# A change to a kernel

A Trainium2 kernel in raw Bass. Each change is traced through the code before it is run; then its result is given, and at the end why.

## The inputs

From the reference program:

~~~python
kernel_name = 'mk_flamingo_gated_d1_seqx_r4_f0c29f'
~~~

The reference program's inputs, by name, type and shape:

~~~text
x: float32 [64, 128, 512]
ctx_2048: float32 [64, 128, 512]
g_xattn: float32 [1]
g_ffn: float32 [1]
L0_xattn_Wh: float32 [4, 128, 128]
L0_xattn_wg_w: float32 [512, 512]
L0_xattn_wo_w: float32 [512, 512]
L0_xattn_gn_gamma: float32 [512]
L0_xattn_gn_beta: float32 [512]
L0_ffn_gate_w: float32 [1408, 512]
L0_ffn_up_w: float32 [1408, 512]
L0_ffn_down_w: float32 [512, 1408]
L0_ffn_gate_s: float32 [1408]
L0_ffn_up_s: float32 [1408]
L0_ffn_down_s: float32 [512]
~~~

## The kernel

This version passes the check below. Parts that the changes do not touch are left out, as marked.

~~~python
import numpy as np
import concourse.bass as bass
from concourse import mybir
from contextlib import ExitStack
B, S, D, H, HD, NI = 64, 128, 512, 4, 128, 11
INTER = NI * 128
NG = B // 4
# ... lines 8 to 21 stand in the diff
        self.engine, self.s, self.seen = engine, s, {}
    def wait_ge(self, name, value):
        if self.seen.get(name, 0) < value:
            self.seen[name] = value
# ... lines 26 to 31 stand in the diff
        p.wait_ge("h", 11 * g + j + 1)
    else:
        p.wait_ge("oe", 4 * g + j - 11 + 1)
def gated_layer(nc, x, ctx_t, wh, wh_t, wg, wo, gate_t, up_t, down_t, cols, rows, decay, eye, out):
# ... lines 36 to 40 left out
    with stack:
        def sb(name, shape, dt=f32):
            return stack.enter_context(nc.sbuf_tensor(name, shape, dt))
        def f(ap):
            return ap.bitcast(f32)
        gate = sb("gate", [128, 4, INTER], f32r)
        up = sb("up", [128, 4, INTER], f32r)
        xreg = sb("xreg", [128, NI * 512], f32r)
        wgs = [xreg[:, 2048 * i:2048 * i + 2048].rearrange("p (k n) -> p k n", k=4) for i in range(2)]
        gs_ = [xreg[:, 4096 + 512 * i:4608 + 512 * i].rearrange("p (h n) -> p h n", h=4) for i in range(2)]
        g4 = [xreg[:, 4096 + 512 * i:4608 + 512 * i] for i in range(2)]
        misc = sb("misc", [128, 1216])
        acc = misc[:, 0:512].rearrange("p (h n) -> p h n", h=4)
# ... lines 54 to 59 stand in the diff
        reg = sb("reg", [128, 84 * 256], f32r)
        def part(kib, n, **dims):
            v = reg[:, 256 * kib:256 * kib + n * int(np.prod(list(dims.values())))]
            names = list(dims)
# ... lines 64 to 67 left out
        ct = [[part(52 + 16 * b + 8 * i, 512, h=4) for i in range(2)] for b in range(2)]
# ... lines 69 to 72 left out
        hid = [part(22 * i, 512, i=NI) for i in range(2)]
# ... lines 74 to 77 left out
        wyt = [sb(f"wyt{i}", [128, 4, 256], f32r) for i in range(2)]
        vs_first = [part(4 + 4 * i, 512, b=2) for i in range(2)]
        wyt_first = [part(2 * i, 128, k=4) for i in range(2)]
        xr = sb("xr", [128, 8, 512])
        xn = sb("xn", [128, 2, 512])
        tmp = sb("tmp", [128, 4, 512])
        raw = sb("raw", [128, 4, 512])
        colsb = sb("colsb", [128, 2 * NI + 2])
        rowsb = sb("rowsb", [128, 3, 512])
        ident = sb("ident", [128, 128])
        tg = sb("tg", [128, 2])
        st = sb("st", [128, 4, 6])
        mv = sb("mv", [128, 8, 2])
        rs = sb("rs", [128, 8])
        st2 = sb("st2", [128, 4, 6])
        mv2 = sb("mv2", [128, 8, 2])
        rs2 = sb("rs2", [128, 8])
        low = sb("low", [128, 24])
        lowm = sb("lowm", [128, 1])
        ones = sb("ones", [128, 1])
        nhalf = sb("nhalf", [128, 1])
        flag = sb("flag", [1, 1], i32)
        gamma, beta, ds = rowsb[:, 0, :], rowsb[:, 1, :], rowsb[:, 2, :]
        yb = tmp[:, 3, :]
# ... lines 102 to 105 left out
        pyb = stack.enter_context(nc.psum_tensor("pyb", [128, 512], f32))
        pz = [po[:, i, :, :].rearrange("p a n -> p (a n)") for i in range(2)]
        v_s = nc.dram_tensor("v_scratch", [128, B, D], f32, kind="Internal").ap()
        w_s = nc.dram_tensor("w_scratch", [128, B, D], f32, kind="Internal").ap()
# ... lines 110 to 117 stand in the diff
        down_flat = down_t.rearrange("(p a) n -> p (a n)", p=128)
        wo_v = wo.rearrange("(k p) n -> p k n", p=128)
        chunks = ([(gate_t[128 * k:128 * k + 128, :], gate_s[128 * k:128 * k + 128, :], gate[:, k, :]) for k in range(4)]
                  + [(up_t[128 * k:128 * k + 128, :], up_s[128 * k:128 * k + 128, :], up[:, k, :]) for k in range(4)]
# ... lines 122 to 134 left out
        def py(t):
            if t in (1, 3):
                return banks[0]
            return ptb[:, :, :].rearrange("p k n -> p (k n)") if t % 2 else pyb[:, :]
        def vs_of(p):
            return vs_first if p == 1 else vs_later
        def wyt_of(t):
            if t in (1, 3):
                return wyt_first
            return [w[:, :, 128 * (t % 2):128 * (t % 2) + 128] for w in wyt]
        def wo_from(k):
            return xr[:, 4 + k, :] if k < 3 else stg[:, 0:512]
        def x2_pair(q, i):
            return x2t[i][:, :, 256 * (q % 2):256 * (q % 2) + 256]
# ... lines 149 to 151 left out
        def _(e):
            p = Program(e, s)
            def x_load(q):
# ... lines 155 to 157 left out
                if q >= 4:
                    p.wait_ge("xn", 2 * q - 6)
                e.dma_start(xr[:, 2 * q % 8:2 * q % 8 + 2, :], x_v[:, 2 * q:2 * q + 2, :]).then_inc(s[f"xl{q % 4}"], 16)
            def ct_load(g, hp):
                if g == 1:
                    p.wait_ge(*(("ctlf", 2) if hp == 0 else ("ctlo", ctl(0, 3))))
                elif g:
                    p.wait_ge("ctlo", ctl(g - 1, 2 * hp + 1))
                e.dma_start(raw[:, 2 * hp:2 * hp + 2, :],
                            ct_v[:, 2 * hp:2 * hp + 2, 512 * g:512 * g + 512]).then_inc(s[f"ct{hp}"], 16)
            def v_store(t):
                p.wait_ge("vev", t + 1)
                e.dma_start(v_s[:, t, :], tmp[:, 2 + t % 2, :]).then_inc(s[f"vst{t % 2}"], 16)
            def w_store(t):
                p.wait_ge("wev", t + 1)
                e.dma_start(w_s[:, t, :], tmp[:, t % 2, :]).then_inc(s[f"wst{t % 2}"], 16)
            def low_load(c, half):
                n = 2 * c + half
                p.wait_ge("low", n)
# ... lines 177 to 183 stand in the diff
                p.wait_ge("vst0", 16 * (q + 1))
                p.wait_ge("vst1", 16 * (q + 1))
                e.dma_start(raw[:, 0:2, :], v_s[:, 2 * q:2 * q + 2, :]).then_inc(s["vld"], 16)
            def w_load(t):
                if t >= 6:
                    p.wait_ge("wyb", t - 5)
                elif t >= 2:
                    p.wait_ge("tbw", t - 1)
                else:
                    p.wait_ge("ctlo", ctl(NG - 1, 3))
# ... lines 194 to 221 stand in the diff
            e.dma_start(xr[:, 6, :].rearrange("p (h n) -> p h n", h=4), wh_t.rearrange("h e d -> e h d")).then_inc(s["whr"], 16)
            x_load(1)
            ct_load(0, 1)
            e.dma_start(xr[:, 7, :].rearrange("p (h n) -> p h n", h=4), wh.rearrange("h d e -> d h e")).then_inc(s["whr2"], 16)
            ct_load(0, 0)
            x_load(2)
            e.dma_start(tmp[:, :, :], wg.rearrange("(k p) n -> p k n", p=128)).then_inc(s["wgr"], 16)
# ... lines 229 to 231 left out
            for g in range(NG):
# ... lines 233 to 236 left out
                if g < 12:
                    src, dst, _ = chunks[g]
                    e.dma_start(dst, src).then_inc(s[f"scr{g}"], 16)
                if 1 <= g <= 8:
                    p.wait_ge(f"scr{g - 1}", 16)
                    _, src, dst = chunks[g - 1]
                    e.dma_start(f(dst), src).then_inc(s[f"wld{g - 1}"], 16)
                w_store(0 if g == 0 else 4 * g - (1 if more else 2))
                if not more:
                    v_load(0)
                    v_store(4 * g)
                    v_store(4 * g + 1)
                    p.wait_ge("xn", 63)
                    e.dma_start(xr[:, 4:7, :], wo_v[:, 0:3, :]).then_inc(s["wor"], 16)
                    v_store(4 * g + 2)
                    w_load(0)
                    v_load(1)
                    v_store(4 * g + 3)
                    w_load(1)
                    x_again(0)
# ... lines 257 to 277 left out
                if g == NG - 2:
                    p.wait_ge("xn", 60)
                    e.dma_start(xr[:, 3, :], decay).then_inc(s["dec"], 16)
# ... lines 281 to 283 left out
            x_again(1)
            v_load(2)
            w_store(LATE)
            w_store(LATE + 1)
            w_store(LATE + 2)
            w_load(2)
            w_load(3)
# ... lines 291 to 296 stand in the diff
            p.wait_ge("v", B)
# ... lines 298 to 341 stand in the diff
            p = Program(e, s)
            def xt_hi(t):
                p.wait_ge("tbx", t + 1)
                e.copy(xt_to(t, 0), bank_x(t)).then_inc(s["tbxh"])
            def z_hi(n):
                p.wait_ge("z", n + 1)
                e.copy(zt[:, 0, n % 4, :], pz[n % 2]).then_inc(s["zhi"])
            def ct_first(h):
                p.wait_ge(f"ct{h // 2}", 16)
                e.copy(ct[0][0][:, h, :], raw[:, h, :]).then_inc(s["cthf"])
            def wg_hi(k):
                p.wait_ge("wgr", 16)
                e.copy(wgs[0][:, k, :], tmp[:, k, :]).then_inc(s["wghi"])
            def v_out(t):
                p.wait_ge("v", t + 1)
                if t >= 2:
                    p.wait_ge(f"vst{t % 2}", 16 * (t // 2))
                else:
                    p.wait_ge("wglo", 3 + t)
                e.copy(tmp[:, 2 + t % 2, :].rearrange("p (h n) -> p h n", h=4), ps[t % 2][:, :, 0, :]).then_inc(s["vev"])
            def w_out(t):
                p.wait_ge("w", t + 1)
                if t >= 2:
                    p.wait_ge(f"wst{t % 2}", 16 * (t // 2))
                else:
                    p.wait_ge("wglo", t + 1)
                e.activation(tmp[:, t % 2, :], pw(t), ACT.Relu).then_inc(s["wev"])
            def v_hi(q):
                p.wait_ge("vld", 16 * (q + 1))
                if q == 0:
                    p.wait_ge("v", B - 4)
                elif q == 1:
                    p.wait_ge("w", LATE)
                else:
                    p.wait_ge("o", 1 if q == 2 else q)
                e.copy(vs_of(q)[0], raw[:, 0:2, :]).then_inc(s["vhi"])
            def wo_hi(k):
                p.wait_ge("wor" if k < 3 else "wor3", 16)
                p.wait_ge("v", B - 4)
                e.copy(wos[0][k], wo_from(k)).then_inc(s["wohi"])
            def wy_hi(t):
# ... lines 383 to 385 left out
                elif t:
                    p.wait_ge("wo", {2: 1, 3: 2}.get(t, t))
                e.copy(wyt_of(t)[0][:, :, :], bank_y(t)).then_inc(s["tbwh"])
            def x2_hi(t):
# ... lines 390 to 402 stand in the diff
            def silu(g, j):
                m, n = 11 * g + j, 15 * g + j
                p.wait_ge("gm", m + 1)
                if m >= 3:
                    p.wait_ge("hlo", m - 2)
# ... lines 408 to 410 left out
                e.activation(tmp[:, m % 3, :], banks[2 * (n % 2)], ACT.Silu, scale=colsb[:, j:j + 1]).then_inc(s["si"])
# ... lines 412 to 414 left out
            e.copy(g4[0], pz[0]).then_inc(s["Ghi"])
# ... lines 416 to 418 left out
            e.copy(whs[:, 0, :, :], xr[:, 7, :].rearrange("p (h n) -> p h n", h=4)).then_inc(s["whhi"])
            ct_first(0)
            ct_first(1)
            for g in range(NG):
# ... lines 423 to 441 left out
                if not more:
                    v_out(4 * g + 2)
                    v_hi(0)
# ... lines 445 to 460 left out
            e.activation(tg[:, :], colsb[:, 2 * NI:2 * NI + 2], ACT.Tanh).then_inc(s["tg"])
            v_hi(1)
# ... lines 463 to 469 left out
            v_hi(2)
            x2_hi(0)
            x2_hi(1)
            w_out(LATE + 3)
# ... lines 474 to 499 stand in the diff
        def _(e):
            p = Program(e, s)
            def stats(t):
                if t:
                    p.wait_ge(f"xl{t // 2 % 4}", 16 * (t // 8 + 1))
                else:
                    p.wait_ge("xf", 16)
                e.bn_stats(st[:, t % 4, :], xr[:, t % 8, :]).then_inc(s["st"])
                p.wait_ge("st", t + 1)
                e.bn_aggr(mv[:, t % 8, :], st[:, t % 4, :]).then_inc(s["mv"])
            def norm(t):
# ... lines 511 to 514 left out
                e.tensor_scalar(xn[:, t % 2, :], xr[:, t % 8, :], mv[:, t % 8, 0:1], rs[:, t % 8:t % 8 + 1],
                                ALU.subtract, ALU.mult).then_inc(s["xn"])
            def xt_lo(t):
                p.wait_ge("tbxh", t + 1)
                e.tensor_tensor(xt_to(t, 1), bank_x(t), f(xt_to(t, 0)), ALU.subtract).then_inc(s["tbxe"])
            def z_lo(n):
                p.wait_ge("zhi", n + 1)
                e.tensor_tensor(zt[:, 1, n % 4, :], pz[n % 2], f(zt[:, 0, n % 4, :]), ALU.subtract).then_inc(s["zlo"])
            def ct_first(h):
                p.wait_ge("cthf", h + 1)
                e.tensor_tensor(ct[0][1][:, h, :], raw[:, h, :], f(ct[0][0][:, h, :]), ALU.subtract).then_inc(s["ctlf"])
            def wg_lo(k):
                p.wait_ge("wghi", k + 1)
                e.tensor_tensor(wgs[1][:, k, :], tmp[:, k, :], f(wgs[0][:, k, :]), ALU.subtract).then_inc(s["wglo"])
            def v_acc(t):
                p.wait_ge("vev", t + 1)
                if t:
                    p.wait_ge("acc", t)
                    e.tensor_tensor(acc, acc, ps[t % 2][:, :, 1, :], ALU.add).then_inc(s["acc"])
                else:
                    e.tensor_copy(acc, ps[0][:, :, 1, :]).then_inc(s["acc"])
            def low_bits(c, half):
                n = 2 * c + half
                if c < 8:
                    src = chunks[c][2][:, 704 * half:704 * half + 704].bitcast(u32)
                    p.wait_ge(f"wld{c}", 16)
                else:
                    src = stg[:, :].bitcast(u32)
                    p.wait_ge("lowld", 16 * (n - 15))
                e.tensor_scalar(stg[:, :].bitcast(u32), src, 0xFFF, None, ALU.bitwise_and).then_inc(s["and"])
                p.wait_ge("and", n + 1)
                e.tensor_reduce(low[:, n:n + 1], stg[:, :].bitcast(i32), AX.X, ALU.max).then_inc(s["low"])
            def v_lo(q):
                p.wait_ge("vhi", q + 1)
                e.tensor_tensor(vs_of(q)[1], raw[:, 0:2, :], f(vs_of(q)[0]), ALU.subtract).then_inc(s["vlo"])
            def wo_lo(k):
                p.wait_ge("wohi", k + 1)
                p.wait_ge("v", B)
                e.tensor_tensor(wos[1][k], wo_from(k), f(wos[0][k]), ALU.subtract).then_inc(s["wolo"])
            def halves(ap):
                return ap.rearrange("p (a n) -> p a n", a=2)
            def y_stats(t):
                p.wait_ge("o", t // 2 + 1)
                e.bn_stats(st[:, t % 4, :], po[:, :, t % 2, :]).then_inc(s["st"])
                p.wait_ge("st", B + t + 1)
                e.bn_aggr(mv[:, t % 8, :], st[:, t % 4, :]).then_inc(s["mv"])
            yb_read = [("vst1", 16 * (B // 2))]
            def y_to(t):
                return yb if t < 4 else tbuf[:, t % 2, :]
            def y_scaled(t):
                p.wait_ge("mv", B + t + 1)
                p.wait_ge("rows", 16)
                if t < 4:
                    p.wait_ge(*yb_read[0])
                    yb_read[0] = ("wy", t + 1)
# ... lines 570 to 579 stand in the diff
                p.wait_ge("y1", t + 1)
                p.wait_ge("rs", B + t + 1)
                e.scalar_tensor_tensor(y_to(t), y_to(t), rs[:, t % 8:t % 8 + 1], beta, ALU.mult, ALU.add).then_inc(s["y2"])
                p.wait_ge("y2", t + 1)
                p.wait_ge(f"wl{t % 2}", 16 * (t // 2 + 1))
                e.tensor_tensor(raw[:, 2 + t % 2, :], raw[:, 2 + t % 2, :], y_to(t), ALU.mult).then_inc(s["wy"])
            def wy_lo(t):
                p.wait_ge("tbwh", t + 1)
                e.tensor_tensor(wyt_of(t)[1][:, :, :], bank_y(t), f(wyt_of(t)[0][:, :, :]), ALU.subtract).then_inc(s["tbwe"])
# ... lines 589 to 605 stand in the diff
                p.wait_ge("rs2", t + 1)
                p.wait_ge("mv2", t + 1)
                p.wait_ge("x1", t + 1)
                if t >= 6:
# ... lines 610 to 639 stand in the diff
                p.wait_ge("ds", 1)
                p.wait_ge(*yb_read[0])
# ... lines 642 to 649 stand in the diff
            stats(2)
            norm(1)
            stats(3)
# ... lines 653 to 657 left out
            e.tensor_tensor(g4[1], pz[0], f(g4[0]), ALU.subtract).then_inc(s["Glo"])
# ... lines 659 to 661 left out
            e.tensor_tensor(whs[:, 1, :, :], xr[:, 7, :].rearrange("p (h n) -> p h n", h=4), f(whs[:, 0, :, :]),
                            ALU.subtract).then_inc(s["whlo"])
# ... lines 664 to 666 left out
            for g in range(NG):
# ... lines 668 to 691 left out
                if not more:
                    v_acc(4 * g + 2)
                    v_lo(0)
# ... lines 695 to 720 left out
            p.wait_ge("xn", B)
            e.tensor_tensor(xr[:, 7, :].rearrange("p (h n) -> p h n", h=4), acc,
                            xr[:, 3, :].rearrange("p (h n) -> p h n", h=4), ALU.mult).then_inc(s["ad"])
            p.wait_ge("ad", 1)
            e.scalar_tensor_tensor(xr[:, 7, :], xr[:, 7, :], -1.0, xr[:, 7, :], ALU.mult, ALU.max).then_inc(s["ad"])
            p.wait_ge("ad", 2)
            e.tensor_scalar(a_sb[0][:, :], xr[:, 7, :], 1.0, None, ALU.max).then_inc(s["ahi"])
            p.wait_ge("ahi", 1)
            e.scalar_tensor_tensor(a_sb[1][:, :], xr[:, 7, :], 1.0, f(a_sb[0][:, :]), ALU.max,
                                   ALU.subtract).then_inc(s["alo"])
            p.wait_ge("lows", 1)
            e.tensor_copy(flag[:, :], ptb[0:1, 0, 0:1]).then_inc(s["flag"])
            wo_lo(0)
            wo_lo(1)
            v_lo(1)
            y_stats(0)
            y_stats(1)
            y_scaled(0)
            y_second(0)
            y_scaled(1)
            wo_lo(2)
            wo_lo(3)
            y_second(1)
            wy_lo(0)
            y_stats(2)
            y_stats(3)
            y_scaled(2)
            wy_lo(1)
            y_second(2)
            x1(0)
            y_scaled(3)
            wy_lo(2)
            y_second(3)
            stats2(0)
            x1(1)
            wy_lo(3)
            norm2(0)
            stats2(1)
            x1(2)
            norm2(1)
            stats2(2)
            x2_lo(0)
            x1(3)
            norm2(2)
            stats2(3)
            x2_lo(1)
            norm2(3)
            v_lo(2)
            x2_lo(2)
            x2_lo(3)
# ... lines 771 to 829 stand in the diff
            p = Program(e, s)
            powers = [0]
            def power(dst, var, eps, name):
                e.tensor_scalar(dst, var, eps, None, ALU.add).then_inc(s["eps"])
                powers[0] += 1
                p.wait_ge("eps", powers[0])
                e.tensor_tensor(dst, dst, nhalf[:, :], ALU.pow).then_inc(s[name])
# ... lines 837 to 839 left out
            def y_rstd(t):
                p.wait_ge("mv", B + t + 1)
                power(rs[:, t % 8:t % 8 + 1], mv[:, t % 8, 1:2], 1e-3, "rs")
            def rstd2(t):
                p.wait_ge("mv2", t + 1)
                power(rs2[:, t % 8:t % 8 + 1], mv2[:, t % 8, 1:2], 1e-5, "rs2")
            def ct_split(g, h):
                p.wait_ge(f"ct{h // 2}", 16 * (g + 1))
                if g >= 2:
                    p.wait_ge("v", 4 * g - 4)
                hi, lo = ct[g % 2][0][:, h, :], ct[g % 2][1][:, h, :]
# ... lines 851 to 856 stand in the diff
            rstd(0)
            rstd(1)
            rstd(2)
# ... lines 860 to 879 left out
            y_rstd(0)
            y_rstd(1)
            y_rstd(2)
            y_rstd(3)
            rstd2(0)
# ... lines 885 to 900 stand in the diff
            def three(dst, lhs, rhs, k, n):
                for i, (a, b) in enumerate(((0, 0), (0, 1), (1, 0))):
                    last = e.matmul(dst, lhs[a], rhs[b], start=(k == 0 and i == 0), stop=(k == n - 1 and i == 2))
                return last
            def four(bank, src):
                for k in range(4):
                    last = e.transpose(bank[:, k, :], src[:, 128 * k:128 * k + 128], ident[:, :])
                return last
            def xt(t):
                p.wait_ge("xn", t + 1)
# ... lines 911 to 913 left out
                four(bank_x(t), xn[:, t % 2, :]).then_inc(s["tbx"])
# ... lines 915 to 921 left out
            def v(t, half):
# ... lines 923 to 931 left out
                for h in (2 * half, 2 * half + 1):
                    for n, (i, q) in enumerate(((0, 0), (1, 0), (0, 1))):
                        last = e.matmul(ps[t % 2][:, h, :, :], ct[g % 2][i][:, h, 128 * b:128 * b + 128],
# ... lines 935 to 937 left out
            def w(t):
# ... lines 939 to 945 left out
                for k in range(4):
                    if t == 0:
                        p.wait_ge("wglo", k + 1)
                    last = three(pw(t), [q[:, k, 128 * (t % 4):128 * (t % 4) + 128] for q in xnt[t // 4 % 2]],
# ... lines 950 to 956 stand in the diff
                for h in range(4):
                    last = three(po[:, h // 2, :, 128 * (h % 2):128 * (h % 2) + 128], [a[:, h, :] for a in a_parts],
                                 [b[:, :, 128 * h:128 * h + 128] for b in vs_of(q)], 0, 1)
                last.then_inc(s["o"])
            def wy_t(t):
                p.wait_ge("wy", t + 1)
# ... lines 963 to 967 left out
                if t in (2, 3):
                    p.wait_ge("tbwe", t - 1)
                four(bank_y(t), raw[:, 2 + t % 2, :]).then_inc(s["tbw"])
            def x2_t(t):
                p.wait_ge("xn2", t + 1)
                if t < 2:
                    p.wait_ge("tbwe", t + 3)
                else:
                    p.wait_ge("tb2e", t - 1)
# ... lines 977 to 983 stand in the diff
                    last = three(py(t), [q[:, k, :] for q in wyt_of(t)], [q[k] for q in wos], k, 4)
                if 3 in ks:
                    last.then_inc(s["wo"])
            def product(exact, dst, lhs, rhs, k, n, left):
                act, wt = (rhs, lhs) if left else (lhs, rhs)
                pairs = [(wt, act[0]), (wt, act[1])] if exact else [(f(wt), f(act[0])), (wt, act[1])]
                for i, (a, b) in enumerate(pairs):
                    l, r = (a, b) if left else (b, a)
                    last = e.matmul(dst, l, r, start=(k == 0 and i == 0), stop=(k == n - 1 and i == 1))
                return last
            def up_mm(exact, g, j):
                n = 15 * g + j
                if j == 0:
                    p.wait_ge("tb2e", 2 * g + 4)
                    if g == 0:
# ... lines 999 to 1002 left out
                        p.wait_ge("flag", 1)
# ... lines 1004 to 1010 left out
            def down_mm(exact, g, t):
# ... lines 1012 to 1014 left out
                p.wait_ge("hlo", 11 * g + 10)
                if g == 0:
                    p.wait_ge("dld", 16)
                for i in range(NI):
                    if i == NI - 1:
# ... lines 1020 to 1039 stand in the diff
                            down_mm(exact, g, step - 11)
            xt(0)
            p.wait_ge("whr", 16)
            wt = xr[:, 6, :].rearrange("p (h n) -> p h n", h=4)
# ... lines 1044 to 1097 left out
            wo_mm(0, range(4))
            wo_mm(1, (0, 1))
            wy_t(2)
            wo_mm(1, (2, 3))
            wo_mm(2, (0, 1))
            wy_t(3)
            wo_mm(2, (2, 3))
            wo_mm(3, (0, 1))
            x2_t(0)
            wo_mm(3, (2, 3))
# ... lines 1108 to 1112 left out
            p.wait_ge("flag", 1)
            some_low = e.alloc_register("some_low")
            e.reg_load(some_low, flag[0:1, 0:1])
# ... lines 1116 to 1128 left out
def kernel(x, ctx_2048, g_xattn, g_ffn, L0_xattn_Wh, L0_xattn_wg_w, L0_xattn_wo_w, L0_xattn_gn_gamma, L0_xattn_gn_beta,
# ... lines 1130 to 1136 left out
    c = {k: _np.asarray(v) for k, v in dict(
        x=x, ctx=ctx_2048, gx=g_xattn, gf=g_ffn, wh=L0_xattn_Wh, wg=L0_xattn_wg_w, wo=L0_xattn_wo_w,
        gamma=L0_xattn_gn_gamma, beta=L0_xattn_gn_beta, gw=L0_ffn_gate_w, uw=L0_ffn_up_w, dw=L0_ffn_down_w,
        gs=L0_ffn_gate_s, us=L0_ffn_up_s, ds=L0_ffn_down_s).items()}
    arrays = {
        "in_x": laid(c["x"]),
        "in_ctx_t": laid(c["ctx"].transpose(2, 0, 1).reshape(D, B * S)),
# ... lines 1144 to 1153 left out
        "in_rows": laid(_np.broadcast_to(_np.stack([c["gamma"], c["beta"], c["ds"]]), (128, 3, D))),
# ... lines 1155 to 1158 left out
    args = [nc.dram_tensor(n, a.shape, _mybir.dt.from_np(a.dtype), kind="ExternalInput").ap() for n, a in arrays.items()]
    args.append(nc.dram_tensor("out", (B, S, D), _mybir.dt.float32, kind="ExternalOutput").ap())
# ... lines 1161 to 1163 left out
~~~

## The check

Each version is built for the chip and then run in the instruction-level simulator with its race detector on. The run must end, and the outputs must be finite and agree with the reference within bounds. A version can fail by a data race, a semaphore race, a deadlock, NaN or inf, wrong values, a read of memory that it has not written, or a refusal by the build. The simulator fills memory that was never written with NaN and refuses most reads of bytes that still belong to an earlier tile.

## Change 1, to the kernel above

~~~diff
--- before.py
+++ after.py
@@ -8,14 +8,15 @@
 LATE = B - 4
 SEMAPHORES = (
     ["xf", "eye", "whr", "whr2", "wgr", "cols", "rows", "dec", "wor", "wor3", "dld", "outb", "lowld", "vld"]
-    + [f"{name}{i}" for name in ("xl", "xa", "out") for i in range(4)]
-    + [f"{name}{i}" for name in ("ct", "vst", "wst", "wl", "wys", "wyl", "x2s", "x2l") for i in range(2)]
+    + [f"xl{i}" for i in range(4)]
+    + [f"{name}{i}" for name in ("ct", "vst", "wst", "wl", "xa", "x1s", "res", "out") for i in range(2)]
+    + ["wys", "wyl", "x2s", "x2l"]
     + [f"scr{c}" for c in range(12)] + [f"wld{c}" for c in range(8)]
     + ["ones", "eps", "rs", "rs2", "cthi", "ctlo"]
     + ["G", "tbx", "tbw", "tb2", "z", "v", "w", "lows", "o", "wo", "gm", "um", "dn"]
     + ["tbxh", "tbwh", "tb2h", "Ghi", "whhi", "cthf", "zhi", "wghi", "vev", "wev", "vhi", "wohi", "tg", "si", "hhi"]
     + ["st", "mv", "xn", "tbxe", "tbwe", "tb2e", "Glo", "whlo", "ctlf", "zlo", "wglo", "acc", "and", "low", "lowm"]
-    + ["ad", "ahi", "alo", "flag", "vlo", "wolo", "y1", "y2", "wy", "wyb", "x2b", "x1", "st2", "mv2", "xn2", "ds", "h", "hlo"]
+    + ["ad", "ahi", "alo", "flag", "vlo", "vlop", "wolo", "y1", "y2", "wy", "wylo", "wyb", "x2b", "x1", "st2", "mv2", "xn2", "ds", "h", "hlo"]
     + ["oe", "of"])
 class Program:
     def __init__(self, engine, s):
@@ -26,6 +27,10 @@
             self.engine.wait_ge(self.s[name], value)
 def ctl(g, h):
     return 4 * g + h - 1
+def first_step(q):
+    return 15 * (q - 2) // 4 - 1
+def pieces(n):
+    return [(q, n - first_step(q)) for q in range(2, B // 2) if 0 <= n - first_step(q) <= 9]
 def slot_free(p, n):
     g, j = divmod(n, 15)
     if j < 11:
@@ -54,6 +59,7 @@
         stg = misc[:, 512:1216]
         tbuf = misc[:, 0:1024].rearrange("p (t n) -> p t n", t=2)
         turned = [sb(f"turned{i}", [128, 4, 256]) for i in range(2)]
+        xbuf = sb("xbuf", [128, 2, 512])
         down = xreg[:, 0:NI * 512].rearrange("p (i n) -> p i n", i=NI)
         a_sb = [sb(f"a{i}", [128, 512], f32r) for i in range(2)]
         a_parts = [a[:, :].rearrange("p (h n) -> p h n", h=4) for a in a_sb]
@@ -110,8 +116,9 @@
         gate_s = nc.dram_tensor("gate_scratch", [D, INTER], f32, kind="Internal").ap()
         up_s = nc.dram_tensor("up_scratch", [D, INTER], f32, kind="Internal").ap()
         down_s = nc.dram_tensor("down_scratch", [INTER, D], f32, kind="Internal").ap()
-        wy_s = [nc.dram_tensor(f"wy_scratch{i}", [2, 128, D], f32, kind="Internal").ap() for i in range(2)]
-        x2_s = [nc.dram_tensor(f"x2_scratch{i}", [2, 128, D], f32, kind="Internal").ap() for i in range(2)]
+        wy_s = nc.dram_tensor("wy_scratch", [2, 128, D], f32, kind="Internal").ap()
+        x2_s = nc.dram_tensor("x2_scratch", [B // 2, 2, 128, D], f32, kind="Internal").ap()
+        x1_s = nc.dram_tensor("x1_scratch", [128, B, D], f32, kind="Internal").ap()
         x_v = x.rearrange("b s d -> s b d")
         out_v = out.rearrange("b s d -> s b d")
         ct_v = ctx_t.rearrange("(h p) n -> p h n", p=128)
@@ -177,7 +184,9 @@
                 at = 1408 * (c - 8) + 704 * half
                 e.dma_start(stg[:, :], down_flat[:, at:at + 704]).then_inc(s["lowld"], 16)
             def v_load(q):
-                if q:
+                if q >= 4:
+                    p.wait_ge("vlop", q - 3)
+                elif q:
                     p.wait_ge("vlo", q)
                 else:
                     p.wait_ge("ctlo", ctl(NG - 1, 3))
@@ -194,28 +203,48 @@
                 p.wait_ge(f"wst{t % 2}", 16 * (t // 2 + 1))
                 e.dma_start(raw[:, 2 + t % 2, :], w_s[:, t, :]).then_inc(s[f"wl{t % 2}"], 16)
             def x_again(q):
-                if q >= 4:
-                    p.wait_ge(f"out{q % 4}", 16 * (q // 4))
-                elif q < 2:
+                if q >= 2:
+                    p.wait_ge(f"x1s{q % 2}", 16 * (q // 2))
+                else:
                     p.wait_ge("xn", 2 * q + 58)
                     if q:
                         p.wait_ge("ad", 1)
+                e.dma_start(xr[:, 2 * (q % 2):2 * (q % 2) + 2, :], x_v[:, 2 * q:2 * q + 2, :]).then_inc(s[f"xa{q % 2}"], 16)
+            def x1_store(q):
+                p.wait_ge("x1", 2 * q + 2)
+                e.dma_start(x1_s[:, 2 * q:2 * q + 2, :], xr[:, 2 * (q % 2):2 * (q % 2) + 2, :]).then_inc(s[f"x1s{q % 2}"], 16)
+            def residual(q):
+                p.wait_ge(f"x1s{q % 2}", 16 * (q // 2 + 1))
+                if q >= 2:
+                    p.wait_ge(f"out{q % 2}", 16 * (q // 2))
                 else:
                     p.wait_ge("wolo", 4)
                     p.wait_ge("alo", 1)
-                e.dma_start(xr[:, 2 * q % 8:2 * q % 8 + 2, :], x_v[:, 2 * q:2 * q + 2, :]).then_inc(s[f"xa{q % 4}"], 16)
+                e.dma_start(xr[:, 4 + 2 * (q % 2):6 + 2 * (q % 2), :], x1_s[:, 2 * q:2 * q + 2, :]).then_inc(s[f"res{q % 2}"], 16)
             def out_store(q):
                 p.wait_ge("of", 2 * q + 2)
-                e.dma_start(out_v[:, 2 * q:2 * q + 2, :], xr[:, 2 * q % 8:2 * q % 8 + 2, :]).then_inc(s[f"out{q % 4}"], 16)
-            def across(q, name, tiles, scratch):
-                n, i = q // 2, q % 2
-                p.wait_ge(f"{name}b", 2 * q - 2)
-                e.dma_start(scratch[i].rearrange("t p n -> p t n"), tiles).then_inc(s[f"{name}s{i}"], 16)
-                p.wait_ge(f"{name}s{i}", 16 * n)
-                src = scratch[i].rearrange("t (u r) (c a j) -> a r c (t u) j", u=4, c=4, a=4)
-                for block_row in range(4):
-                    dst = turned[i][32 * block_row:32 * block_row + 32, :, :].rearrange("r c (x j) -> r c x j", j=32)
-                    e.dma_start(dst, src[block_row]).then_inc(s[f"{name}l{i}"], 16)
+                e.dma_start(out_v[:, 2 * q:2 * q + 2, :], xr[:, 4 + 2 * (q % 2):6 + 2 * (q % 2), :]).then_inc(s[f"out{q % 2}"], 16)
+            def wy_out(q):
+                p.wait_ge("wyb", 2 * q - 2)
+                e.dma_start(wy_s.rearrange("t p n -> p t n"), tbuf).then_inc(s["wys"], 16)
+            def x2_out(q):
+                p.wait_ge("x2b", 2 * q - 2)
+                e.dma_start(x2_s[q].rearrange("t p n -> p t n"), xbuf[:, :, :]).then_inc(s["x2s"], 16)
+            def blocks_in(scratch, dst, name):
+                src = scratch.rearrange("t (u r) (c a j) -> a r c (t u) j", u=4, c=4, a=4)
+                for a in range(4):
+                    to = dst[32 * a:32 * a + 32, :, :].rearrange("r c (x j) -> r c x j", j=32)
+                    e.dma_start(to, src[a]).then_inc(s[name], 16)
+            def wy_in(q):
+                p.wait_ge("wys", 16 * (q - 1))
+                if q > 2:
+                    p.wait_ge("wylo", q - 2)
+                blocks_in(wy_s, turned[0], "wyl")
+            def x2_in(q):
+                p.wait_ge("x2s", 16 * (q - 1))
+                if q > 2:
+                    p.wait_ge("tb2e", q + 2)
+                blocks_in(x2_s[q], turned[1], "x2l")
             e.dma_start(xr[:, 0, :], x_v[:, 0, :]).then_inc(s["xf"], 16)
             e.dma_start(ident[:, :], eye).then_inc(s["eye"], 16)
             e.dma_start(xr[:, 1, :], x_v[:, 1, :]).then_inc(s["xl0"], 16)
@@ -291,6 +320,7 @@
             w_load(4)
             w_load(5)
             w_store(LATE + 3)
+            v_load(3)
             for c in range(8, 12):
                 p.wait_ge(f"scr{c}", 16)
             p.wait_ge("w", B)
@@ -298,44 +328,39 @@
             p.wait_ge("ad", 1)
             e.dma_start(f(down), down_s.rearrange("(i p) n -> p i n", p=128)).then_inc(s["dld"], 16)
             for g in range(NG):
-                nxt = g + 1 < NG
-                a, q = 4 * (g + 1), 2 * (g + 1)
                 for step in range(15):
                     if step == 0 and g:
                         out_store(2 * g - 1)
-                    if nxt:
-                        if step == 0 and g == 0:
-                            v_load(q + 1)
-                        if step == 1:
-                            w_load(a + 2)
+                    if step == 0 and g == 0:
+                        x1_store(0)
+                        x1_store(1)
+                    if step == 4:
+                        residual(2 * g)
+                        residual(2 * g + 1)
+                    for q, piece in pieces(15 * g + step):
+                        if piece == 3:
+                            wy_out(q)
+                            if q + 1 < B // 2:
+                                w_load(2 * q + 2)
+                                w_load(2 * q + 3)
+                            wy_in(q)
+                            if q + 2 < B // 2:
+                                v_load(q + 2)
+                        if piece == 4:
                             x_again(q)
-                            across(q, "wy", tbuf, wy_s)
-                        if step == 2:
-                            w_load(a + 3)
-                        if step == 3:
-                            x_again(q + 1)
-                            if g + 2 < NG:
-                                v_load(q + 2)
-                        if step == 4 and g + 2 < NG:
-                            w_load(a + 4)
-                        if step == 5:
-                            across(q + 1, "wy", tbuf, wy_s)
-                            if g + 2 < NG:
-                                w_load(a + 5)
-                        if step == 8:
-                            across(q, "x2", tbuf, x2_s)
-                        if step == 10:
-                            across(q + 1, "x2", tbuf, x2_s)
-                        if step == 12 and g + 2 < NG:
-                            v_load(q + 3)
+                        if piece == 9:
+                            x2_out(q)
+                            x1_store(q)
+                    if g + 1 < NG and step in (9, 12):
+                        x2_in(2 * g + (2 if step == 9 else 3))
                     if step == 13:
                         out_store(2 * g)
             p.wait_ge("of", B - 1)
-            e.dma_start(out_v[:, B - 2, :], xr[:, (B - 2) % 8, :]).then_inc(s["outb"], 16)
+            e.dma_start(out_v[:, B - 2, :], xr[:, 6, :]).then_inc(s["outb"], 16)
             p.wait_ge("of", B)
-            e.dma_start(out_v[:, B - 1, :], xr[:, (B - 1) % 8, :]).then_inc(s["out3"], 16)
-            for i in range(4):
-                p.wait_ge(f"out{i}", 16 * (B // 8))
+            e.dma_start(out_v[:, B - 1, :], xr[:, 7, :]).then_inc(s["out1"], 16)
+            p.wait_ge("out0", 16 * (B // 4))
+            p.wait_ge("out1", 16 * (B // 4))
             p.wait_ge("outb", 16)
         @block.scalar
         def _(e):
@@ -390,13 +415,13 @@
                 p.wait_ge("tb2", t + 1)
                 e.copy(x2_to(t, 0), bank_y(t)).then_inc(s["tb2h"])
             def wy_pair_hi(q):
-                p.wait_ge(f"wyl{q % 2}", 64 * (q // 2))
+                p.wait_ge("wyl", 64 * (q - 1))
                 p.wait_ge("wo", 2 * q if q > 2 else 3)
-                e.copy(wyt[0][:, :, :], turned[q % 2][:, :, :]).then_inc(s["tbwh"])
+                e.copy(wyt[0][:, :, :], turned[0][:, :, :]).then_inc(s["tbwh"])
             def x2_pair_hi(q):
-                p.wait_ge(f"x2l{q % 2}", 64 * (q // 2))
+                p.wait_ge("x2l", 64 * (q - 1))
                 p.wait_ge("um", 11 * (q // 2))
-                e.copy(x2_pair(q, 0), turned[q % 2][:, :, :]).then_inc(s["tb2h"])
+                e.copy(x2_pair(q, 0), turned[1][:, :, :]).then_inc(s["tb2h"])
             def hidden_hi(m):
                 p.wait_ge("h", m + 1)
                 e.copy(hid[0][:, m % 11, :], tmp[:, m % 3, :]).then_inc(s["hhi"])
@@ -474,26 +499,16 @@
             x2_hi(2)
             x2_hi(3)
             for g in range(NG):
-                nxt = g + 1 < NG
-                a, q = 4 * (g + 1), 2 * (g + 1)
                 for step in range(15):
-                    if nxt and step == 0 and g == 0:
-                        v_hi(q + 1)
                     if 1 <= step <= 11:
                         hidden_hi(11 * g + step - 1)
-                    if nxt:
-                        if step == 5:
+                    for q, piece in pieces(15 * g + step):
+                        if piece == 1 and q + 1 < B // 2:
+                            v_hi(q + 1)
+                        if piece == 6:
                             wy_pair_hi(q)
-                        if step == 8:
-                            wy_pair_hi(q + 1)
-                        if step == 10 and g + 2 < NG:
-                            v_hi(q + 2)
-                        if step == 11:
-                            x2_pair_hi(q)
-                        if step == 13:
-                            x2_pair_hi(q + 1)
-                        if step == 14 and g + 2 < NG:
-                            v_hi(q + 3)
+                    if g + 1 < NG and step in (11, 13):
+                        x2_pair_hi(2 * g + (2 if step == 11 else 3))
                     if step < 11:
                         silu(g, step)
         @block.vector
@@ -570,10 +585,8 @@
                 elif t < 6:
                     p.wait_ge("alo", 1)
                     p.wait_ge("wolo", 4)
-                elif t % 4 < 2:
-                    p.wait_ge("x2s1", 16 * (t // 4 - 1))
-                else:
-                    p.wait_ge("wys0", 16 * (t // 4))
+                else:
+                    p.wait_ge("wys", 16 * (t // 2 - 2))
                 e.scalar_tensor_tensor(halves(y_to(t)), po[:, :, t % 2, :], mv[:, t % 8, 0:1], halves(gamma), ALU.subtract,
                                        ALU.mult).then_inc(s["y1"])
             def y_second(t):
@@ -589,17 +602,14 @@
             def wy_blocks(t):
                 p.wait_ge("wy", t + 1)
                 e.transpose(tbuf[:, t % 2, :], raw[:, 2 + t % 2, :]).then_inc(s["wyb"])
-            def wy_pair_lo(q):
-                p.wait_ge("tbwh", q + 3)
-                e.tensor_tensor(wyt[1][:, :, :], turned[q % 2][:, :, :], f(wyt[0][:, :, :]), ALU.subtract).then_inc(s["tbwe"])
             def x1(t):
                 p.wait_ge("wo", t + 1)
-                p.wait_ge(f"xa{t // 2 % 4}", 16 * (t // 8 + 1))
+                p.wait_ge(f"xa{t // 2 % 2}", 16 * (t // 4 + 1))
                 p.wait_ge("tg", 1)
-                e.scalar_tensor_tensor(xr[:, t % 8, :], py(t), tg[:, 0:1], xr[:, t % 8, :], ALU.mult, ALU.add).then_inc(s["x1"])
+                e.scalar_tensor_tensor(xr[:, t % 4, :], py(t), tg[:, 0:1], xr[:, t % 4, :], ALU.mult, ALU.add).then_inc(s["x1"])
             def stats2(t):
                 p.wait_ge("x1", t + 1)
-                e.bn_stats(st2[:, t % 4, :], xr[:, t % 8, :]).then_inc(s["st2"])
+                e.bn_stats(st2[:, t % 4, :], xr[:, t % 4, :]).then_inc(s["st2"])
                 p.wait_ge("st2", t + 1)
                 e.bn_aggr(mv2[:, t % 8, :], st2[:, t % 4, :]).then_inc(s["mv2"])
             def norm2(t):
@@ -610,30 +620,25 @@
                     p.wait_ge("x2b", t - 5)
                 elif t >= 2:
                     p.wait_ge("tb2", t - 1)
-                e.tensor_scalar(xn[:, t % 2, :], xr[:, t % 8, :], mv2[:, t % 8, 0:1], rs2[:, t % 8:t % 8 + 1],
+                e.tensor_scalar(xn[:, t % 2, :], xr[:, t % 4, :], mv2[:, t % 8, 0:1], rs2[:, t % 8:t % 8 + 1],
                                 ALU.subtract, ALU.mult).then_inc(s["xn2"])
             def x2_lo(t):
                 p.wait_ge("tb2h", t + 1)
                 e.tensor_tensor(x2_to(t, 1), bank_y(t), f(x2_to(t, 0)), ALU.subtract).then_inc(s["tb2e"])
             def x2_blocks(t):
                 p.wait_ge("xn2", t + 1)
-                if t % 4 < 2:
-                    p.wait_ge("wys1", 16 * (t // 4))
-                else:
-                    p.wait_ge("x2s0", 16 * (t // 4))
-                e.transpose(tbuf[:, t % 2, :], xn[:, t % 2, :]).then_inc(s["x2b"])
+                if t >= 6:
+                    p.wait_ge("x2s", 16 * (t // 2 - 2))
+                e.transpose(xbuf[:, t % 2, :], xn[:, t % 2, :]).then_inc(s["x2b"])
             def x2_pair_lo(q):
                 p.wait_ge("tb2h", q + 3)
-                e.tensor_tensor(x2_pair(q, 1), turned[q % 2][:, :, :], f(x2_pair(q, 0)), ALU.subtract).then_inc(s["tb2e"])
+                e.tensor_tensor(x2_pair(q, 1), turned[1][:, :, :], f(x2_pair(q, 0)), ALU.subtract).then_inc(s["tb2e"])
             def hidden(g, j):
                 m, n = 11 * g + j, 15 * g + j
                 p.wait_ge("si", m + 1)
                 p.wait_ge("um", m + 1)
                 e.scalar_tensor_tensor(tmp[:, m % 3, :], banks[2 * (n % 2) + 1], colsb[:, NI + j:NI + j + 1], tmp[:, m % 3, :],
                                        ALU.mult, ALU.mult).then_inc(s["h"])
-            def hidden_lo(m):
-                p.wait_ge("hhi", m + 1)
-                e.tensor_tensor(hid[1][:, m % 11, :], tmp[:, m % 3, :], f(hid[0][:, m % 11, :]), ALU.subtract).then_inc(s["hlo"])
             def finish(t):
                 g, j = divmod(t, 4)
                 p.wait_ge("dn", t + 1)
@@ -642,8 +647,8 @@
                 e.tensor_tensor(yb, banks[2 * ((15 * g + 11 + j) % 2)], ds, ALU.mult).then_inc(s["oe"])
                 yb_read[0] = ("of", t + 1)
                 p.wait_ge("oe", t + 1)
-                p.wait_ge("xn2", t + 1)
-                e.tensor_tensor(xr[:, t % 8, :], xr[:, t % 8, :], yb, ALU.add).then_inc(s["of"])
+                p.wait_ge(f"res{t // 2 % 2}", 16 * (t // 4 + 1))
+                e.tensor_tensor(xr[:, 4 + t % 4, :], xr[:, 4 + t % 4, :], yb, ALU.add).then_inc(s["of"])
             stats(0)
             stats(1)
             norm(0)
@@ -771,59 +776,43 @@
             p.wait_ge("rows", 16)
             p.wait_ge("tg", 1)
             e.tensor_scalar(ds, ds, tg[:, 1:2], None, ALU.mult).then_inc(s["ds"])
+            y_stats(4)
+            y_scaled(4)
             for g in range(NG):
-                nxt = g + 1 < NG
-                a, q = 4 * (g + 1), 2 * (g + 1)
                 for step in range(15):
-                    if nxt and step == 0 and g == 0:
-                        y_stats(a)
-                        y_scaled(a)
-                        y_stats(a + 1)
-                        y_scaled(a + 1)
-                        v_lo(q + 1)
+                    if 1 <= step <= 11:
+                        hidden(g, step - 1)
                     if step == 0 and g:
                         finish(4 * g - 1)
-                    if 1 <= step <= 11:
-                        hidden(g, step - 1)
-                        hidden_lo(11 * g + step - 1)
                     if step >= 12:
                         finish(4 * g + step - 12)
-                    if nxt:
-                        if step in (0, 1, 4, 5):
-                            t = a + {0: 0, 1: 1, 4: 2, 5: 3}[step]
+                    for q, piece in pieces(15 * g + step):
+                        t = 2 * q
+                        if piece == 8:
+                            norm2(t)
+                            norm2(t + 1)
+                            x2_blocks(t)
+                            x2_blocks(t + 1)
+                        if piece == 2:
+                            wy_blocks(t)
+                            y_second(t + 1)
+                            wy_blocks(t + 1)
+                        if piece == 1:
+                            y_stats(t + 1)
+                            y_scaled(t + 1)
                             y_second(t)
-                            wy_blocks(t)
-                        if step in (2, 3):
-                            y_stats(a + step)
-                            y_scaled(a + step)
-                        if step == 6:
-                            wy_pair_lo(q)
-                        if step in (7, 9):
-                            t = a + step - 7
+                    for q, piece in pieces(15 * g + step):
+                        t = 2 * q
+                        if piece == 0:
+                            y_stats(t)
+                            y_scaled(t)
+                        if piece == 7:
                             x1(t)
                             stats2(t)
                             x1(t + 1)
                             stats2(t + 1)
-                        if step == 8:
-                            wy_pair_lo(q + 1)
-                        if step in (8, 10):
-                            t = a + step - 8
-                            norm2(t)
-                            norm2(t + 1)
-                            x2_blocks(t)
-                            x2_blocks(t + 1)
-                        if step == 11:
-                            x2_pair_lo(q)
-                        if step == 13:
-                            x2_pair_lo(q + 1)
-                    if g + 2 < NG:
-                        if step == 11:
-                            v_lo(q + 2)
-                        if step in (13, 14):
-                            y_stats(a + 4 + step - 13)
-                            y_scaled(a + 4 + step - 13)
-                        if step == 14:
-                            v_lo(q + 3)
+                    if g + 1 < NG and step in (11, 14):
+                        x2_pair_lo(2 * g + (2 if step == 11 else 3))
             finish(B - 1)
         @block.gpsimd
         def _(e):
@@ -851,6 +840,15 @@
                 e.tensor_copy(hi, raw[:, h, :]).then_inc(s["cthi"])
                 p.wait_ge("cthi", ctl(g, h))
                 e.tensor_tensor(lo, raw[:, h, :], f(hi), ALU.subtract).then_inc(s["ctlo"])
+            def v_pair_lo(q):
+                p.wait_ge("vhi", q + 1)
+                e.tensor_tensor(vs_of(q)[1], raw[:, 0:2, :], f(vs_of(q)[0]), ALU.subtract).then_inc(s["vlop"])
+            def wy_pair_lo(q):
+                p.wait_ge("tbwh", q + 3)
+                e.tensor_tensor(wyt[1][:, :, :], turned[0][:, :, :], f(wyt[0][:, :, :]), ALU.subtract).then_inc(s["wylo"])
+            def hidden_lo(m):
+                p.wait_ge("hhi", m + 1)
+                e.tensor_tensor(hid[1][:, m % 11, :], tmp[:, m % 3, :], f(hid[0][:, m % 11, :]), ALU.subtract).then_inc(s["hlo"])
             e.memset(ones[:, :], 1.0).then_inc(s["ones"])
             e.memset(nhalf[:, :], -0.5).then_inc(s["ones"])
             p.wait_ge("ones", 2)
@@ -885,16 +883,21 @@
             rstd2(1)
             rstd2(2)
             rstd2(3)
-            for g in range(1, NG):
-                a = 4 * g
-                y_rstd(a)
-                y_rstd(a + 1)
-                y_rstd(a + 2)
-                y_rstd(a + 3)
-                rstd2(a)
-                rstd2(a + 1)
-                rstd2(a + 2)
-                rstd2(a + 3)
+            y_rstd(4)
+            for g in range(NG):
+                for step in range(15):
+                    if 1 <= step <= 11:
+                        hidden_lo(11 * g + step - 1)
+                    for q, piece in pieces(15 * g + step):
+                        if piece in (0, 1):
+                            y_rstd(2 * q + piece)
+                        if piece == 2 and q + 1 < B // 2:
+                            v_pair_lo(q + 1)
+                        if piece == 6:
+                            wy_pair_lo(q)
+                        if piece == 7:
+                            rstd2(2 * q)
+                            rstd2(2 * q + 1)
         @block.tensor
         def _(e):
             p = Program(e, s)
@@ -950,7 +953,7 @@
                                  [q[:, k, :] for q in wgs], k, 4)
                 last.then_inc(s["w"])
             def o(q):
-                p.wait_ge("vlo", q + 1)
+                p.wait_ge(*(("vlo", q + 1) if q < 3 else ("vlop", q - 2)))
                 p.wait_ge("alo", 1)
                 if q:
                     p.wait_ge("y1", 2 * q)
@@ -977,7 +980,7 @@
                 four(bank_y(t), xn[:, t % 2, :]).then_inc(s["tb2"])
             def wo_mm(t, ks):
                 if 0 in ks:
-                    p.wait_ge("tbwe", t + 1 if t < 4 else t // 2 + 3)
+                    p.wait_ge(*(("tbwe", t + 1) if t < 4 else ("wylo", t // 2 - 1)))
                     p.wait_ge("wolo", 4)
                     p.wait_ge(*{0: ("wev", LATE), 1: ("vev", B), 4: ("x1", 3), 5: ("tb2e", 4)}.get(t, ("x1", t - 1)))
                 for k in ks:
@@ -1020,20 +1023,15 @@
                         p.wait_ge("hlo", 11 * g + 11)
                     last = product(exact, banks[2 * (n % 2)], [hid[0][:, i, sl], hid[1][:, i, sl]], down[:, i, :], i, NI, False)
                 last.then_inc(s["dn"])
-            def attention(g, step):
-                a, q = 4 * g, 2 * g
-                if step == (2 if g == 1 else 1):
-                    o(q + 1)
-                if step in (7, 9):
-                    wo_mm(a + step - 7, range(4))
-                    wo_mm(a + step - 6, range(4))
-                if step == 13 and g + 1 < NG:
-                    o(q + 2)
             def ffn(exact):
                 for g in range(NG):
                     for step in range(15):
-                        if g + 1 < NG:
-                            attention(g + 1, step)
+                        for q, piece in pieces(15 * g + step):
+                            if piece == 0:
+                                o(q)
+                            if piece == 7:
+                                wo_mm(2 * q, range(4))
+                                wo_mm(2 * q + 1, range(4))
                         if step < 11:
                             up_mm(exact, g, step)
                         else:
~~~

### Trace

1. The diff, hunk by hunk.
- Semaphores: `xa`, `out` shrink to two; `x1s`, `res` are new; `wys`, `wyl`, `x2s`, `x2l` become single; `vlop`, `wylo` are new.
- `first_step`, `pieces`: a schedule of pieces 0 to 9 per pair q.
- `xbuf` [128,2,512] is new in SBUF.
- DRAM: `wy_s` becomes one buffer, `x2_s` one per q, `x1_s` is new.
- Sync: `v_load`, `x_again`, `x1_store`, `residual`, `out_store`, `wy_out`, `x2_out`, `wy_in`, `x2_in`; the loop and the tail.
- Scalar: the pair copies read `turned[0]` and `turned[1]`; new schedule.
- Vector: x1, stats2 and norm2 use `xr[:, t % 4]`; finish uses `xr[:, 4 + t % 4]`; `wy_pair_lo` and `hidden_lo` leave.
- GpSimd: gains `v_pair_lo`, `wy_pair_lo`, `hidden_lo`.
- Tensor: `o` and `wo_mm` wait on `vlop` and `wylo`; `attention` is replaced by pieces.

2. Schedule. `15 * (q - 2) // 4 - 1` gives -1, 2, 6, 10, 14, 17 for q = 2..7, and 107 for q = 31. Piece 0 of q=2 falls at -1; `y_stats(4)`, `y_scaled(4)` and `y_rstd(4)` are issued before the loops, while `o(2)` would sit in left-out tensor lines. Piece 9 of q=31 is at 116 of 240, so attention runs well ahead of the FFN, which explains one `x2_s` slice per q.

3. Space. `xbuf` adds 4096 bytes. Printed buffers per partition: gate, up and xreg 3×22528 = 67584; misc 4864; turned 8192; xbuf 4096; a 4096; reg 86016; wyt 8192; xr 16384; xn 4096; tmp 8192; raw 8192; rowsb 6144; ident 512; colsb 96; small ones about 504. The sum is 227160. Against 224 KiB = 229376 that leaves 2216 bytes. Without xbuf it is 223064, already above 208 KiB in a passing kernel, so no 16 KiB scratch is being reserved here. Some left-out lines may allocate more, so this is not fully closed, but nothing printed exceeds the limit.

4. GpSimd legality. `v_pair_lo` reads raw and vs, `wy_pair_lo` reads turned and wyt, `hidden_lo` reads tmp and hid. All are SBUF, so the no-PSUM rule holds. Each waits on the copy that writes its source: `vhi`, `tbwh`, `hhi`.

5. Do the `xr` slots 0 to 3 get overwritten while still read? `x_again(2)` at step 3 waits `x1s0` 16, so the store of q=0 is finished. Norm2 of t=0,1 also reads the slot. `wy_out(2)` at step 2 waits `wyb` 2, incremented by vector instructions issued after norm2(3) on a strict FIFO engine. For later q, `x2_out(q-2)` at piece 9, near first_step(q)+1, waits `x2b` 2(q-2)-2, whose last transpose waits `xn2`. It precedes `x_again(q)` on sync. Closed.

6. Residual and output. `residual(0)` and `residual(1)` wait `wolo` 4 and `alo` 1, so slots 4 to 7 are free. Later, `residual(2g)` waits `out0` 16g, which counts `out_store(0)..out_store(2g-2)`; the last was issued at step 13 of group g-1. `residual(2g+1)` waits `out1` 16g, issued at step 0 of g. Finish waits `res` 16*(t//4+1), correct for pair t//2. At the tail, out0 has 16 stores and out1 has 15 plus the final one, both 256 = 16*(B//4). Closed.

7. Counts for new names. `vlop` starts at q=3: o(3) waits 1, and v_load(4) waits 1. `wylo` starts at q=2: wo_mm(4) waits 1. `tbwh` q+3 = 5 for q=2, four single copies plus one. `wyl` reaches 64*(q-1). `tb2e` q+2 = 5 before `x2_in(3)`. `x2_blocks(6)` waits x2s 16, after `x2_out(2)`, so only one x2_out is outstanding at a time. All agree.

8. Deadlock? For q=3: o at step 2, v_hi(4) at 3, y_second at 3 and 4, wy_out at 5, wy_pair_hi and wy_pair_lo at 8, wo_mm and x1 at 9, rstd2 at 9, norm2 at 10, x2_out at 11, x2_in at 12. On tensor, wo_mm(7) waits `x1` 7, from vector's x1(6) in that same step, whose earlier `hidden` needs only the previous step's up_mm. No cycle appears in the printed loops.

9. `tbuf`. `y_scaled(t)`, t≥6, waits `wys` 16*(t//2-2): t=6 waits 16, the store of q=2. The SBUF side is protected from the next overwrite.

10. The DRAM side. `wy_out(q)` writes the only `wy_s`; `wy_in(q)` reads it with four DMAs on `wyl`. Does anything make `wy_out(3)` wait for the reads of `wy_in(2)`? Its only wait is `p.wait_ge("wyb", 2 * q - 2)` = wyb 4. Sync itself never waits `wyl`. Between `wy_in(2)` at step 2 and `wy_out(3)` at step 5 it waits `vlop` 1, `vst0` and `vst1` 80, `x1s0` 16, `x1s1` 16, `wolo` and `alo`; none follows `wyl` 64. The `wylo` wait inside `wy_in(3)` comes after `wy_out(3)`.

11. Can wyb 4 imply it through another engine? wy_blocks(7) runs on vector at step 4, after y_second(7), which needs `rs` (GpSimd step 3), `wl1` and y1; y_scaled needs o(3) and `wys` 16. The first `wyl` wait is `wy_pair_hi(2)` on scalar, piece 6, step 5. At step 4 vector's hidden(3) needs silu(3), issued at scalar step 3, and up_mm(3). GpSimd reaches wy_pair_lo(2) at step 5, and tensor reaches wo_mm(4) at step 6. All of these come later than wy_blocks(7), so no path leads from wyl 64 to wyb 4.

12. A middle trip: q=10, first_step 29, wy_out at 32. q=9 has first_step 25; wy_pair_hi(9) is at 31, while wy_blocks(21) is also at 31 and its hidden depends on scalar work of step 30. Again unordered.

13. Could queue order close it? Both are sync DMAs, but the Trainium skill's DMA page says nothing orders DMAs across the 16 engines and makes the completion semaphore the ordering an author has. The write of 2×128×512 floats and the blocked reads split over partitions differently, so they share no per-engine order. A write of pair 3 over bytes that `wy_in(2)` may still be reading stays unordered. The removed code alternated `wy_s[i]` by q%2, which put a whole further pair between reuse.

14. `x1_s` and `x2_s` have distinct slices per q, read after `x1s` and `x2s` waits, so they have no such reuse.

15. Ranking. The write-after-read on `wy_s`, first at `wy_out(3)` against `wy_in(2)`, is missing on every schedule as an ordering, even if timing usually lets the reads finish. Space is the lesser doubt. The forecast is that the race detector reports a data race on the DRAM scratch.

Verdict before the run: it fails with a data race (chance of passing: 20 in 100).

### Result

The version failed with a data race.

~~~text
RaceCondition: Single-core race (core 0)
WRITE(wy_scratch) without proper synchronization with prior op READ(wy_scratch) that updates s_wyl to 1808, but this WRITE only waited on s_wyl >= 1792. Both are SDMA packets (numbered per (queue, engine) ring, over the whole run, in the order their producers registered them): prior is packets on HWDGE queue of SP (qSPDynamicHW) engines 0,1,2,3,4,5,6,7,8,9,10,11,12,13,14,15 (#638 on engine 0); current is packets on HWDGE queue of SP (qSPDynamicHW) engines 0,1,2,3,4,5,6,7,8,9,10,11,12,13,14,15 (#647 on engine 0): the two DMAs spray these bytes over their engines differently (or the simulator do [cut]
Prior Instruction I-1293 :  SP DMACopy wait:S[s_wylo]>=28 out=[dt.float32@turned0_set:[[1024, 32], [32, 32], [1, 32]]] in=[dt.float32@wy_scratch_set:[[128, 128], [16384, 8], [1, 32]]] queue=qSPDynamicHW mode=Copy oob_is_err=True cce_op=AluOpType.bypass single_packet=False ant_dge_precooked=False  update:S[s_wyl]+=16
Current Instruction I-1308 :  SP DMACopy wait:S[s_wyb]>=60 out=[dt.float32@wy_scratch_set:[[512, 128], [65536, 2], [1, 512]]] in=[dt.float32@misc_set:[[1216, 128], [512, 2], [1, 512]]] queue=qSPDynamicHW mode=Copy oob_is_err=True cce_op=AluOpType.bypass single_packet=False ant_dge_precooked=True  update:S[s_wys]+=16
~~~

## Why change 1 failed

Another version passed the same check. Against the failing version:

~~~diff
--- before.py
+++ after.py
@@ -226,6 +226,8 @@
                 e.dma_start(out_v[:, 2 * q:2 * q + 2, :], xr[:, 4 + 2 * (q % 2):6 + 2 * (q % 2), :]).then_inc(s[f"out{q % 2}"], 16)
             def wy_out(q):
                 p.wait_ge("wyb", 2 * q - 2)
+                if q > 2:
+                    p.wait_ge("wyl", 64 * (q - 2))
                 e.dma_start(wy_s.rearrange("t p n -> p t n"), tbuf).then_inc(s["wys"], 16)
             def x2_out(q):
                 p.wait_ge("x2b", 2 * q - 2)
~~~

`wy_out(q)` rewrites the single `wy_s` after waiting only for `wyb`, while `wy_in(q - 1)` may still be reading it. The write with `wyb>=60` is q = 31. The read that waits `wylo>=28` and lifts `wyl` to 1808 = 64·28 + 16 is the first of the four reads of `wy_in(30)`. The known 1792 covers the reads only up to q = 29.

For earlier pairs an indirect chain exists. `v_load(q + 2)` follows `wy_in(q)` on SP, and its `vld` count feeds `v_hi(q + 2)`. Later scalar work (`silu` or `x2_pair_hi`) is then awaited on vector before the next `wy_blocks`. The DMA page says a later descriptor's completion means the earlier ones on that ring have finished reading. At q = 30 the condition `q + 2 < B // 2` is 32 < 32, so no load follows and the chain is gone. That the checker credits this chain is inferred, likely from the reported pair.

The added `p.wait_ge("wyl", 64 * (q - 2))` asks for 1856 at q = 31, which is all four reads of q = 30. This cures the race. The deciding rule is the DMA page's: a completion semaphore orders DMAs, nothing orders them across the 16 engines. A chip could therefore overwrite unread blocks; not run.

The trace in hindsight. The forecast was right. Step 10 decided it, naming the buffer and the missing `wyl` wait. Step 11, "no path leads from wyl 64 to wyb 4", is false: `v_load(4)`, `v_hi(4)` at scalar step 3, then `silu(3)`, then `hidden(3)` ahead of `wy_blocks(7)`. Step 12, "Again unordered", is false: `v_load(11)` at 28, `v_hi(11)` at 30, and `hidden` at 31 precedes `wy_blocks(21)`. Step 13's "A write of pair 3 over bytes that `wy_in(2)` may still be reading stays unordered" is false by the same chain as step 11; that holds only for the write of pair 31 against `wy_in(30)`. Step 15, "first at `wy_out(3)`", is false: the reported write is `wy_out(31)`. Step 8, "wo_mm(7) waits `x1` 7", is false: the value is 6, from x1(5). The run reached the simulator, so the space doubt of step 3, which rested on left-out lines, is settled.

To carry over. When a change cuts alternating DRAM scratch buffers to one, check that each rewrite waits for the previous reads' completion count, and trace the last trip separately, since a guarded later load may have been the only thing ordering the earlier trips.
